# Graph network kernel: new three-engine split of the work in the attention aggregation, with a readability pass over prelude, scores, general attention and convolutions

A Trainium2 kernel in raw Bass, reviewed for correctness before it was run.

## The reference

~~~python
import numpy as np
import jax
import jax.numpy as jnp
def _softmax(x, axis=-1):
    return jax.nn.softmax(x, axis=axis)
def _gelu(x):
    return jax.nn.gelu(x, approximate=True)
def _silu(x):
    return jax.nn.silu(x)
def _sigmoid(x):
    return jax.nn.sigmoid(x)
def _layernorm(x, axis=-1, eps=1e-05):
    m = jnp.mean(x, axis=axis, keepdims=True)
    v = jnp.var(x, axis=axis, keepdims=True)
    return (x - m) / jnp.sqrt(v + eps)
def _scatter_add(tgt, idx, src, axis=0):
    return tgt.at[idx].add(src)
def _segment_sum(src, seg, n):
    return jax.ops.segment_sum(src, seg, n)
kernel_name = 'mk_gnn_preln_d2_gnn_r16_4d0414'
def setup_inputs(seed: int=0):
    np.random.seed(seed)
    _w = jnp.asarray
    def _rec_inputs():
        import jax
        import jax.numpy as jnp
        _gk = jax.random.key(seed)
        x = -0.000202 + 1 * jax.random.normal(jax.random.fold_in(_gk, 1), (6250, 128), jnp.float32)
        src = jax.random.randint(jax.random.fold_in(_gk, 2), (200000,), 0, 6250, jnp.int32)
        dst = jax.random.randint(jax.random.fold_in(_gk, 3), (200000,), 0, 6250, jnp.int32)
        _o = jnp.argsort(dst, stable=True)
        src = src[_o]
        dst = dst[_o]
        return (x, src, dst)
    x, src, dst = _rec_inputs()
    def _L0_gnn_setup():
        import jax, jax.numpy as jnp
        import numpy as np
        N, E = (3125, 50000)
        IN_F, OUT_F, H = (128, 128, 10)
        DH = 13
        def _layer_norm(x, w, b):
            mu = jnp.mean(x, axis=-1, keepdims=True)
            var = jnp.var(x, axis=-1, keepdims=True)
            return (x - mu) * jax.lax.rsqrt(var + 1e-05) * w + b
        key = jax.random.key(seed)
        ks = jax.random.split(key, 12)
        s = 0.05
        return {'h': jax.random.normal(ks[0], (N, IN_F), jnp.float32), 'src': jax.random.randint(ks[1], (E,), 0, N, jnp.int32), 'dst': jax.random.randint(ks[2], (E,), 0, N, jnp.int32), 'ln1_w': jnp.ones((IN_F,), jnp.float32), 'ln1_b': jnp.zeros((IN_F,), jnp.float32), 'W_att': jax.random.normal(ks[3], (IN_F, H * DH), jnp.float32) * s, 'hr_w': jax.random.normal(ks[4], (H * DH, OUT_F), jnp.float32) * s, 'hr_b': jnp.zeros((OUT_F,), jnp.float32), 'in_w': jnp.ones((OUT_F,), jnp.float32), 'in_b': jnp.zeros((OUT_F,), jnp.float32), 'w1': jax.random.normal(ks[5], (OUT_F, 4 * OUT_F), jnp.float32) * s, 'b1': jnp.zeros((4 * OUT_F,), jnp.float32), 'w2': jax.random.normal(ks[6], (4 * OUT_F, OUT_F), jnp.float32) * s, 'b2': jnp.zeros((OUT_F,), jnp.float32)}
    _L0_gnn_all = _L0_gnn_setup()
    _L0_gnn_in = {k: v for k, v in _L0_gnn_all.items() if k in ('ln1_w', 'ln1_b', 'W_att', 'hr_w', 'hr_b', 'in_w', 'in_b', 'w1', 'b1', 'w2', 'b2')}
    del _L0_gnn_all
    def _L1_gnn_setup():
        import jax, jax.numpy as jnp
        import numpy as np
        N_NODES = 6250
        N_EDGES = 37500
        D = 128
        EPS = 1e-05
        def _gcn_conv(x, src, dst, W, b, n_nodes):
            h = x @ W
            loops = jnp.arange(n_nodes, dtype=src.dtype)
            s = jnp.concatenate([src, loops])
            d = jnp.concatenate([dst, loops])
            deg = jax.ops.segment_sum(jnp.ones_like(d, dtype=h.dtype), d, num_segments=n_nodes)
            dis = jnp.where(deg > 0, jax.lax.rsqrt(deg), 0.0)
            norm = dis[s] * dis[d]
            msg = h[s] * norm[:, None]
            out = jax.ops.segment_sum(msg, d, num_segments=n_nodes)
            return out + b
        def _batch_norm(x, gamma, beta):
            mean = jnp.mean(x, axis=0)
            var = jnp.mean(jnp.square(x - mean), axis=0)
            return (x - mean) * jax.lax.rsqrt(var + EPS) * gamma + beta
        key = jax.random.key(seed)
        ks = jax.random.split(key, 16)
        glorot = lambda k, i, o: jax.random.normal(k, (i, o), jnp.float32) * np.sqrt(2.0 / (i + o))
        return {'x': jax.random.normal(ks[0], (N_NODES, D), jnp.float32), 'edge_src': jax.random.randint(ks[1], (N_EDGES,), 0, N_NODES, jnp.int32), 'edge_dst': jax.random.randint(ks[2], (N_EDGES,), 0, N_NODES, jnp.int32), 'W1': glorot(ks[3], D, D), 'b1': jnp.zeros((D,), jnp.float32), 'g1': jnp.ones((D,), jnp.float32), 'be1': jnp.zeros((D,), jnp.float32), 'W2': glorot(ks[4], D, D), 'b2': jnp.zeros((D,), jnp.float32), 'g2': jnp.ones((D,), jnp.float32), 'be2': jnp.zeros((D,), jnp.float32), 'W3': glorot(ks[5], D, D), 'b3': jnp.zeros((D,), jnp.float32)}
    _L1_gnn_all = _L1_gnn_setup()
    _L1_gnn_in = {k: v for k, v in _L1_gnn_all.items() if k in ('W1', 'b1', 'g1', 'be1', 'W2', 'b2', 'g2', 'be2', 'W3', 'b3')}
    del _L1_gnn_all
    return {'x': x, 'src': src, 'dst': dst, 'L0_gnn_ln1_w': _L0_gnn_in['ln1_w'], 'L0_gnn_ln1_b': _L0_gnn_in['ln1_b'], 'L0_gnn_W_att': _L0_gnn_in['W_att'], 'L0_gnn_hr_w': _L0_gnn_in['hr_w'], 'L0_gnn_hr_b': _L0_gnn_in['hr_b'], 'L0_gnn_in_w': _L0_gnn_in['in_w'], 'L0_gnn_in_b': _L0_gnn_in['in_b'], 'L0_gnn_w1': _L0_gnn_in['w1'], 'L0_gnn_b1': _L0_gnn_in['b1'], 'L0_gnn_w2': _L0_gnn_in['w2'], 'L0_gnn_b2': _L0_gnn_in['b2'], 'L1_gnn_W1': _L1_gnn_in['W1'], 'L1_gnn_b1': _L1_gnn_in['b1'], 'L1_gnn_g1': _L1_gnn_in['g1'], 'L1_gnn_be1': _L1_gnn_in['be1'], 'L1_gnn_W2': _L1_gnn_in['W2'], 'L1_gnn_b2': _L1_gnn_in['b2'], 'L1_gnn_g2': _L1_gnn_in['g2'], 'L1_gnn_be2': _L1_gnn_in['be2'], 'L1_gnn_W3': _L1_gnn_in['W3'], 'L1_gnn_b3': _L1_gnn_in['b3']}
def reference(x, src, dst, L0_gnn_ln1_w, L0_gnn_ln1_b, L0_gnn_W_att, L0_gnn_hr_w, L0_gnn_hr_b, L0_gnn_in_w, L0_gnn_in_b, L0_gnn_w1, L0_gnn_b1, L0_gnn_w2, L0_gnn_b2, L1_gnn_W1, L1_gnn_b1, L1_gnn_g1, L1_gnn_be1, L1_gnn_W2, L1_gnn_b2, L1_gnn_g2, L1_gnn_be2, L1_gnn_W3, L1_gnn_b3):
    import jax
    import jax.numpy as jnp
    def _L0_gnn_ref(h, src, dst, ln1_w, ln1_b, W_att, hr_w, hr_b, in_w, in_b, w1, b1, w2, b2):
        import jax, jax.numpy as jnp
        import numpy as np
        N, E = (3125, 50000)
        IN_F, OUT_F, H = (128, 128, 10)
        DH = 13
        def _layer_norm(x, w, b):
            mu = jnp.mean(x, axis=-1, keepdims=True)
            var = jnp.var(x, axis=-1, keepdims=True)
            return (x - mu) * jax.lax.rsqrt(var + 1e-05) * w + b
        n = h.shape[0]
        hn = _layer_norm(h, ln1_w, ln1_b)
        h_skip = hn
        ft = (hn @ W_att).reshape(n, H, DH)
        ft_s = ft[src]
        ft_d = ft[dst]
        scores = jnp.einsum('ehd,ehd->eh', ft_s, ft_d) / jnp.sqrt(jnp.float32(DH))
        m = jax.ops.segment_max(scores, dst, num_segments=n)
        ex = jnp.exp(scores - m[dst])
        z = jax.ops.segment_sum(ex, dst, num_segments=n)
        a = ex / z[dst]
        agg = jax.ops.segment_sum(ft_s * a[:, :, None], dst, num_segments=n)
        out = jax.nn.elu(agg)
        out = out.reshape(n, H * DH) @ hr_w + hr_b
        out = out + h_skip
        out = _layer_norm(out, in_w, in_b)
        skip2 = out
        out = jax.nn.elu(out @ w1 + b1)
        out = jax.nn.elu(out @ w2 + b2)
        return out + skip2
    def _L1_gnn_ref(x, edge_src, edge_dst, W1, b1, g1, be1, W2, b2, g2, be2, W3, b3):
        import jax, jax.numpy as jnp
        import numpy as np
        N_NODES = 6250
        N_EDGES = 37500
        D = 128
        EPS = 1e-05
        def _gcn_conv(x, src, dst, W, b, n_nodes):
            h = x @ W
            loops = jnp.arange(n_nodes, dtype=src.dtype)
            s = jnp.concatenate([src, loops])
            d = jnp.concatenate([dst, loops])
            deg = jax.ops.segment_sum(jnp.ones_like(d, dtype=h.dtype), d, num_segments=n_nodes)
            dis = jnp.where(deg > 0, jax.lax.rsqrt(deg), 0.0)
            norm = dis[s] * dis[d]
            msg = h[s] * norm[:, None]
            out = jax.ops.segment_sum(msg, d, num_segments=n_nodes)
            return out + b
        def _batch_norm(x, gamma, beta):
            mean = jnp.mean(x, axis=0)
            var = jnp.mean(jnp.square(x - mean), axis=0)
            return (x - mean) * jax.lax.rsqrt(var + EPS) * gamma + beta
        n = x.shape[0]
        h = _gcn_conv(x, edge_src, edge_dst, W1, b1, n)
        h = jax.nn.relu(_batch_norm(h, g1, be1))
        h = _gcn_conv(h, edge_src, edge_dst, W2, b2, n)
        h = jax.nn.relu(_batch_norm(h, g2, be2))
        h = jax.nn.relu(_gcn_conv(h, edge_src, edge_dst, W3, b3, n))
        h = _gcn_conv(h, edge_src, edge_dst, W3, b3, n)
        return h
    h = jnp.maximum(_layernorm(x, axis=-1), 0.0)
    x = x + _L0_gnn_ref(h, src, dst, L0_gnn_ln1_w, L0_gnn_ln1_b, L0_gnn_W_att, L0_gnn_hr_w, L0_gnn_hr_b, L0_gnn_in_w, L0_gnn_in_b, L0_gnn_w1, L0_gnn_b1, L0_gnn_w2, L0_gnn_b2)
    h = jnp.maximum(_layernorm(x, axis=-1), 0.0)
    x = x + _L1_gnn_ref(h, src, dst, L1_gnn_W1, L1_gnn_b1, L1_gnn_g1, L1_gnn_be1, L1_gnn_W2, L1_gnn_b2, L1_gnn_g2, L1_gnn_be2, L1_gnn_W3, L1_gnn_b3)
    return x
_drawn_inputs = setup_inputs
def setup_inputs(seed=0):
    import zlib
    import numpy as np
    out = dict(_drawn_inputs(seed))
    spreads = {'L0_gnn_ln1_w': (1.0, 0.2),
     'L0_gnn_ln1_b': (0.0, 0.1),
     'L0_gnn_hr_b': (0.0, 0.1),
     'L0_gnn_in_w': (1.0, 0.2),
     'L0_gnn_in_b': (0.0, 0.1),
     'L0_gnn_b1': (0.0, 0.1),
     'L0_gnn_b2': (0.0, 0.1),
     'L1_gnn_b1': (0.0, 0.8),
     'L1_gnn_g1': (1.0, 0.6),
     'L1_gnn_be1': (0.0, 0.8),
     'L1_gnn_b2': (0.0, 0.8),
     'L1_gnn_g2': (1.0, 0.575),
     'L1_gnn_be2': (0.0, 0.648),
     'L1_gnn_b3': (0.0, 0.1)}
    factors = {'L1_gnn_W1': 8.0, 'L1_gnn_W2': 7.198}
    for name, (base, spread) in spreads.items():
        noise = np.random.default_rng([zlib.crc32(name.encode()), seed]).standard_normal(out[name].shape)
        drawn = base * np.exp(spread * noise) if base else spread * noise
        out[name] = jnp.asarray(drawn.astype(out[name].dtype))
    for name, factor in factors.items():
        out[name] = (out[name] * factor).astype(out[name].dtype)
    return out
~~~

## The kernel before

This version passed the check below.

Parts that the change does not touch are left out, as marked.

~~~python
import concourse.bass as bass
from concourse import mybir
from concourse.alu_op_type import AluOpType as ALU
from contextlib import ExitStack
F32 = mybir.dt.float32
BF16 = mybir.dt.bfloat16
FP16 = mybir.dt.float16
I32 = mybir.dt.int32
ACT = mybir.ActivationFunctionType
AX = mybir.AxisListType
ds = bass.ds
P = 128
D = 128
N = 6250
E = 200000
NT = -(-N // P)
NP = NT * P
N_LAST = N - (NT - 1) * P
H, DH = 10, 13
HD = H * DH
BATCH = 7
NB = NT // BATCH
BW = BATCH * D
GC = 8
GE = GC * P
NG = -(-E // GE)
EP = NG * GE
EJ = EP // P
SUB = 32
NS = NP // SUB
HALF = SUB // 2
NH = NP // HALF
SC = 6
SW = SC * P
STRIP = NT * SUB
KEYS = NT * HALF
TC = 35
TW = TC * P
COARSE = 56
FRONT = 16
EX = -(-(E + TW) // (16 * P)) * 16 * P
EXJ = EX // P
KS = 1024.0
NOWHERE = NP
TAB = NP + P
NEG = -1.0e38
EPS = 1e-5
FORCE_GENERAL = 0.5
UN = 4
GRP = 512
NGR = NP // GRP
SPG = GRP // SUB
CHUNKS = [(0, 16), (16, 16), (32, 17)]
CMAX = 17
def gnn_program(nc, t):
    out = t["out"]
    dram = lambda name, shape, dt: nc.dram_tensor(name, shape, dt).ap()
# ... lines 58 to 69 left out
    with top:
        def sb(name, shape, dt, on=top):
            return on.enter_context(nc.sbuf_tensor(name, shape, dt))
        def pb(name, shape, dt, on):
            return on.enter_context(nc.psum_tensor(name, shape, dt))
        held = []
        def sem(name):
            held.append(nc.alloc_semaphore(name))
# ... lines 78 to 132 left out
def prelude(nc, t, sb, pb, sem, g, ln_batch):
# ... lines 134 to 137 left out
    with ExitStack() as c:
# ... lines 139 to 187 left out
        def _(sp):
# ... lines 189 to 201 left out
            sp.dma_start(src_pad[E:EX].rearrange("(a b) -> a b", a=16),
                         fill_zero[:, 0:(EX - E) // 16]).then_inc(pads_out, 16)
            sp.dma_start(dst_pad[0:FRONT].rearrange("(a b) -> a b", a=1), fill_neg[:]).then_inc(pads_out, 16)
            sp.dma_start(ft_tab[NP:TAB, :], zero_f[:, 0:HD]).then_inc(pads_out, 16)
            sp.dma_start(edge_ft[EP:EX, :].rearrange("(p c) f -> p (c f)", p=P),
                         zero_f[:, 0:(EX - EP) // P * HD]).then_inc(pads_out, 16)
            sp.dma_start(edge_exp[EP:EX, :].rearrange("(p c) f -> p (c f)", p=P),
                         zero_f[:, 0:(EX - EP) // P * H]).then_inc(pads_out, 16)
            sp.wait_ge(pads_out, 8 * 16)
            sp.dma_start(dst_p[:], dst_pad[FRONT:FRONT + EX].rearrange("(p j) -> p j", p=P)).then_inc(lists_in, 16)
            sp.dma_start(src_p[:], src_pad.rearrange("(p j) -> p j", p=P)).then_inc(lists_in, 16)
            sp.dma_start(dst_s[:], dst_pad[FRONT:FRONT + EP].rearrange("(p j) -> p j", p=P)).then_inc(lists_in, 16)
            sp.dma_start(nxt_s[:], dst_pad[FRONT + 1:FRONT + 1 + EP].rearrange("(p j) -> p j", p=P)).then_inc(lists_in, 16)
            sp.dma_start(lasts[0:1, NG - 1:NG], dst_pad[FRONT + E - 1:FRONT + E].rearrange("(a b) -> a b", a=1)
                         ).then_inc(lists_in, 16)
            with nc.allow_non_contiguous_dma(reason="first and last destination of every group"):
                sp.dma_start(lasts[0:1, 0:NG - 1], dst_pad[FRONT:FRONT + EP].rearrange("(g e) -> e g", e=GE)[GE - 1:GE, 0:NG - 1]
                             ).then_inc(lists_in, 16)
                sp.dma_start(bases[0:1, :], dst_pad[FRONT:FRONT + EP].rearrange("(g e) -> e g", e=GE)[0:1, :]
                             ).then_inc(lists_in, 16)
            features["sync"](sp)
            sp.wait_ge(keys_made, 1)
            sp.dma_start(edge_key.rearrange("(p j) k -> p (j k)", p=P),
                         keys[:].rearrange("p j k -> p (j k)")).then_inc(keys_out, 16)
            sp.wait_ge(keys_out, 16)
        @block.vector
        def _(dve):
            link = Chain(dve, dve_chain)
            nc.vector.memset(x_sb[:, NT - 1, :], 0.0)
            nc.vector.memset(fill_no[:], NOWHERE)
            nc.vector.memset(fill_zero[:], 0)
            nc.vector.memset(fill_neg[:], -1)
# ... lines 234 to 239 left out
            features["vector"](dve)
            dve.wait_ge(lists_in, 16 * 7)
            nc.vector.tensor_single_scalar(hi[:], dst_p[:], 4, ALU.logical_shift_right)
            link(nc.vector.tensor_scalar(lo[:], src_p[:], 127, None, ALU.bitwise_and))
# ... lines 244 to 249 left out
            link(nc.vector.tensor_tensor(kf[:, 0, :], kf[:, 0, :], kf[:, 1, :], ALU.add))
            nc.vector.tensor_scalar(keys[:, :, 1], kf[:, 0, :], 1.0 / KS, None, ALU.mult).then_inc(keys_made, 1)
            nc.vector.tensor_copy(base_f[:], bases[:])
            link(nc.vector.tensor_copy(coarse[:], dst_s[:].rearrange("p (j c) -> p j c", c=COARSE)[:, :, 0]))
            J = EJ // COARSE
            link(nc.vector.tensor_tensor(below[:], coarse[:].unsqueeze(1).to_broadcast([P, NH + 1, J]),
                                         thr[:].unsqueeze(2).to_broadcast([P, NH + 1, J]), ALU.is_lt))
            nc.vector.tensor_reduce(below_n[:, 0:NH + 1], below[:], AX.X, ALU.add)
            link(nc.vector.tensor_tensor(falls[:], dst_s[:], nxt_s[:], ALU.is_gt))
            nc.vector.tensor_reduce(below_n[:, NH + 1:NH + 2], falls[:], AX.X, ALU.add).then_inc(counted, 1)
            dve.wait_ge(counts_summed, 1)
            link(nc.vector.tensor_scalar(start_f[:], cnt_ps[0:1, 0:NH + 1], -1.0, 0.0, ALU.add, ALU.max))
            link(nc.vector.tensor_scalar(start_f[:], start_f[:], float(COARSE), None, ALU.mult))
            nc.vector.tensor_copy(starts[:], start_f[:, 0:NH])
            nc.vector.tensor_copy(base_bc[:], base_ps[:, 0:NG])
            sp_ = lambda a, b: odd[:, a:b]
            PT = P // HALF
            nc.vector.tensor_copy(last_f[:], lasts[:])
            nc.vector.tensor_tensor(sp_(NG, NG + NH), start_f[:, 1:NH + 1], start_f[:, 0:NH], ALU.subtract)
            link(nc.vector.tensor_tensor(sp_(NG + NH, NG + NH + NT), start_f[:, PT:NH + 1:PT], start_f[:, 0:NH:PT], ALU.subtract))
            link(nc.vector.tensor_tensor(sp_(0, NG), last_f[:], base_f[:], ALU.subtract))
            link(nc.vector.tensor_scalar(sp_(0, NG), sp_(0, NG), float(P - 1), None, ALU.is_gt))
            nc.vector.tensor_scalar(sp_(NG, NG + NH), sp_(NG, NG + NH), float(SW - COARSE), None, ALU.is_gt)
            link(nc.vector.tensor_scalar(sp_(NG + NH, NG + NH + NT), sp_(NG + NH, NG + NH + NT), float(TW - COARSE), None, ALU.is_gt))
            link(nc.vector.tensor_reduce(irr_part[:], odd[:], AX.X, ALU.add))
            nc.vector.tensor_tensor(irr_part[:], irr_part[:], cnt_ps[0:1, NH + 1:NH + 2], ALU.add)
        @block.scalar
        def _(act):
            act.wait_ge(filled, 1)
            act.wait_ge(x_in, 16 * 7)
            features["scalar"](act)
        @block.tensor
        def _(pe):
            pe.wait_ge(pool_const, 1)
            features["tensor"](pe)
            pe.wait_ge(counted, 1)
            nc.tensor.matmul(cnt_ps[:, 0:NH + 2], ones[:], below_n[:], start=True, stop=True)
            nc.tensor.matmul(base_ps[:, 0:NG], ones[0:1, :], base_f[:], start=True, stop=True).then_inc(counts_summed, 1)
def layer_norm_stats(nc, dve, link, ln, rows, tick):
    for b in range(BATCH):
# ... lines 290 to 297 left out
def node_features(nc, t, sb, pb, sem, g, ln_batch, c):
# ... lines 299 to 368 left out
    def scalar(act):
# ... lines 370 to 377 left out
        def body(i, first, more):
            act.wait_ge(var2, i + 1)
            nc.scalar.activation(b_["sd"][:], b_["mv"][:, :, 1], ACT.Sqrt, bias=eps[:]).then_inc(sd2, 1)
            if more:
                rectify(i + 1)
# ... lines 383 to 406 left out
def scores_and_strips(nc, t, sb, pb, sem, g):
# ... lines 408 to 410 left out
    with ExitStack() as c:
# ... lines 412 to 428 left out
        dist_l = sb("dist_l", [P, SC, P], BF16, c)
        strip = sb("strip", [P, 2, NT, 2, HALF], BF16, c)
        bc_ps = pb("bc_ps", [P, 512], F32, c)
        adj_ps = [pb(f"adj_ps{q}", [P, 512], F32, c) for q in range(4)]
        ftd_ps = [pb(f"ftd_ps{q}", [P, 512], F32, c) for q in range(3)]
        iotas = sem("iotas")
        idx_in = [sem(f"idx_in{u}") for u in range(UN)]
        ek_in = [sem(f"ek_in{u}") for u in range(UN)]
        gathered = [sem(f"gathered{u}") for u in range(UN)]
        fts_out = [sem(f"fts_out{u}") for u in range(UN)]
        score_out = [sem(f"score_out{u}") for u in range(UN)]
        strip_out = [sem(f"strip_out{u}") for u in range(2)]
        rel_made, keys_done, bc_done, dist_done, ohdT_done, ftd_done, prod_done, score_done, adj_done, strip_done, kk_done, dist_l_done, ohl_done = (
            sem("sc_" + s) for s in ("rel_made", "keys_done", "bc_done", "dist_done", "ohdT_done", "ftd_done",
                                     "prod_done", "score_done", "adj_done", "strip_done", "kk_done", "dist_l_done", "ohl_done"))
        tick_pool, tick_sp = sem("sc_tick_pool"), sem("sc_tick_sp")
        QT = ((0, 25), (25, 24))
        block = c.enter_context(nc.Block())
        def steps(engine, body):
            for u in range(UN):
                body(u, 0, u, True, True)
            with engine.Fori(1, NG // UN - 1) as j:
                for u in range(UN):
                    body(j * UN + u, j, u, False, True)
            for u in range(UN):
                body(NG - UN + u, NG // UN - 1, u, False, u < UN - 1)
        def after(i, j, u, first):
# ... lines 456 to 459 left out
        def _(sp):
# ... lines 461 to 464 left out
            def store_scores(i, u):
                sp.wait_ge(score_done, i + 1)
                sp.dma_start(edge_score[ds(i * GE, GE), :].rearrange("(p c) h -> p (c h)", p=P), score[:, u, :]
                             ).then_inc(score_out[u], 16)
            def body(i, j, u, first, more):
                start = [sp.value_load(column(starts, n), min_val=0, max_val=E) for n in (2 * i, 2 * i + 1)]
                base = sp.value_load(column(bases, i), min_val=0, max_val=NP)
                if not first:
                    settle(sp, tick_sp)
                    store_rows(i - UN, j - 1, u)
                    sp.wait_ge(ftd_done, i - UN + 1)
                    settle(sp, tick_sp)
                    sp.wait_ge(adj_done, 2 * (i - UN + 1))
                    settle(sp, tick_sp)
                sp.dma_start(src_ix[:, u, :], src_pad[ds(i * GE, GE)].rearrange("(p c) -> p c", c=GC)
                             ).then_inc(idx_in[u], 16)
                sp.dma_start(dst_ix[:, u, :], dst_pad[ds(i * GE + FRONT, GE)].rearrange("(p c) -> p c", c=GC)
                             ).then_inc(idx_in[u], 16)
                sp.dma_start(win[:, u, :], ft_tab[ds(base, P), :]).then_inc(idx_in[u], 16)
                for a in range(2):
                    sp.dma_start(ek[:, u, a, :, :], edge_key[ds(start[a], SW), :].rearrange("(p c) k -> p c k", c=SC)
# ... lines 486 to 492 left out
            for u in range(UN):
                sp.wait_ge(fts_out[u], 16 * (NG // UN))
                sp.wait_ge(score_out[u], 16 * (NG // UN))
            for u in range(2):
                sp.wait_ge(strip_out[u], 16 * (NG // 2))
        @block.gpsimd
        def _(pool):
            nc.gpsimd.iota(key_i[:], [[1, KEYS]], base=0, channel_multiplier=0, allow_small_or_imprecise_dtypes=True)
            nc.gpsimd.iota(lo_iota[:], [[1, P]], base=0, channel_multiplier=0, allow_small_or_imprecise_dtypes=True)
            nc.gpsimd.iota(neg_p[:], [[0, 1]], base=0, channel_multiplier=-1, allow_small_or_imprecise_dtypes=True
                           ).then_inc(iotas, 1)
            def body(i, j, u, first, more):
                if not first:
                    pool.wait_ge(prod_done, i - UN + 1)
                    pool.wait_ge(fts_out[u], 16 * j)
                pool.wait_ge(idx_in[u], 48 * (j + 1))
# ... lines 509 to 515 left out
        def _(dve):
# ... lines 517 to 525 left out
            def one_hots(i, j, u, first):
# ... lines 527 to 530 left out
                for a in range(2):
                    nc.vector.scalar_tensor_tensor(kk[:, s, a, :], ek[:, u, a, :, 0], column(strip_no, 2 * i + a),
                                                   ek[:, u, a, :, 1], ALU.not_equal, ALU.add).then_inc(kk_done, 1)
                for k in range(SC):
                    nc.vector.tensor_scalar(ohl[:, s, 0, k, :], lo_iota[:], ek[:, u, 0, k, 2:3], None, ALU.is_equal)
                dve.wait_ge(kk_done, 2 * i + 2)
                for a in range(2):
                    for k in range(SC):
                        last = nc.vector.tensor_scalar(ohk[:, s, a, k, :], key_iota[:], kk[:, s, a, k:k + 1], None,
                                                       ALU.is_equal)
                    last.then_inc(keys_done, 1)
            def multiply(i, j, u, one, first):
                dve.wait_ge(gathered[u], 16 * GC * (j + 1))
                dve.wait_ge(ftd_done, i + 1)
                if not one:
                    dve.wait_ge(score_done, i)
                if not first:
                    dve.wait_ge(score_out[u], 16 * j)
                for q, n in ((0, 3), (1, 3), (2, 2)):
                    last = nc.vector.tensor_tensor(prod[:, 3 * q:3 * q + n, :],
                                                   ftd_ps[q][:, 0:n * HD].rearrange("p (b f) -> p b f", f=HD),
                                                   fts[u][:, 3 * q:3 * q + n, :], ALU.mult)
                last.then_inc(prod_done, 1)
                dve.wait_ge(prod_done, i + 1)
                nc.vector.tensor_reduce(score[:, u, :], prod[:].rearrange("p c (h d) -> p (c h) d", d=DH),
                                        AX.X, ALU.add).then_inc(score_done, 1)
            def body(i, j, u, first, more):
                if more:
# ... lines 559 to 579 left out
        def _(act):
            act.wait_ge(iotas, 2)
            def distances(i, a):
                act.wait_ge(bc_done, 2 * i + a + 1)
                nc.scalar.activation(dist[:, a * 512:(a + 1) * 512], bc_ps[:], ACT.Abs, bias=neg_p[:]
                                     ).then_inc(dist_done, 1)
            def destination_one_hot(i, u, first):
                act.wait_ge(dist_done, 2 * i + 2)
                if not (first and u < 2):
                    act.wait_ge(ftd_done, i - 1)
                nc.scalar.activation(ohdT[:, u % 2, :], dist[:], ACT.Relu, bias=1.0, scale=-1.0).then_inc(ohdT_done, 1)
            def source_one_hot(i, j, u, first):
                act.wait_ge(ek_in[u], 32 * (j + 1))
                if not (first and u == 0):
                    act.wait_ge(ohl_done, i)
                for k in range(SC):
                    last = nc.scalar.activation(dist_l[:, k, :], lo_iota[:], ACT.Abs, bias=ek[:, u, 1, k, 2:3], scale=-1.0)
                last.then_inc(dist_l_done, 1)
                if not (first and u < 2):
                    act.wait_ge(adj_done, 2 * (i - 1))
                act.wait_ge(dist_l_done, i + 1)
                nc.scalar.activation(ohl[:, u % 2, 1, :, :], dist_l[:], ACT.Relu, bias=1.0, scale=-1.0
                                     ).then_inc(ohl_done, 1)
            def copy_half(i, a, u):
                act.wait_ge(adj_done, 2 * i + a + 1)
                for q, (t0, m) in enumerate(QT):
                    last = nc.scalar.copy(strip[:, u % 2, t0:t0 + m, a, :],
                                          adj_ps[2 * a + q][:, 0:m * HALF].rearrange("p (t d) -> p t d", d=HALF))
                last.then_inc(strip_done, 1)
            def body(i, j, u, first, more):
                s = u % 2
                nxt = after(i, j, u, first)
                if more:
                    act.wait_ge(ohdT_done, i + 1)
                    distances(i + 1, 0)
                if not (first and u < 2):
# ... lines 616 to 621 left out
                copy_half(i, 1, u)
                act.wait_ge(strip_done, 2 * i + 2)
                act.dma_start(adj[ds(i, 1)].rearrange("a p s -> (a p) s"),
                              strip[:, s].rearrange("p t a d -> p (t a d)")).then_inc(strip_out[s], 16)
# ... lines 626 to 631 left out
        def _(pe):
            def spread(i, a, s):
                if a == 0:
                    pe.wait_ge(rel_made, i + 1)
                if a or not (isinstance(i, int) and i == 0):
                    pe.wait_ge(dist_done, 2 * i + a)
                for k in range(4):
                    last = nc.tensor.matmul(bc_ps[:, k * P:(k + 1) * P],
                                            rel[:, s, 4 * a + k:4 * a + k + 1].to_broadcast([P, P]), ident_bf[:],
                                            start=True, stop=True)
                last.then_inc(bc_done, 1)
            def count(i, a, q, s):
                t0, m = QT[q]
# ... lines 645 to 649 left out
            def body(i, j, u, first, more):
                s = u % 2
                one = first and u == 0
                for a in range(2):
                    pe.wait_ge(keys_done, 2 * i + a + 1)
                    if a:
                        pe.wait_ge(ohl_done, i + 1)
                    if not one:
                        pe.wait_ge(strip_done, 2 * i + a - 1)
                    count(i, a, 0, s)
                    if more:
# ... lines 661 to 673 left out
def softmax_numerators(nc, t, sb, pb, sem, g):
    dst_pad, edge_score, edge_exp, ident = (g[k] for k in ("dst_pad", "edge_score", "edge_exp", "ident"))
    Q = 4
    QJ = EJ // Q
    with ExitStack() as c:
# ... lines 679 to 711 left out
        def _(dve):
# ... lines 713 to 747 left out
            scan(carry[:, 0, :], step_[:, 1, :], step_[:, 0, :], NEG, False)
            scan(carry[:, 1, :], step_[:, 3, :], step_[:, 2, :], NEG, True).then_inc(carries, 1)
            dve.wait_ge(back, 1)
            link(nc.vector.tensor_copy(carry_p[:], back_ps[:, 0:2 * H].rearrange("p (k h) -> p k h", k=2)))
# ... lines 752 to 770 left out
                ins = nc.tensor.transpose(back_ps[:, k * H:(k + 1) * H], carry[:, k, :], ident[0:H, 0:H])
            ins.then_inc(back, 1)
        @block.scalar
        def _(act):
            for n, q in enumerate(reversed(range(Q))):
                act.wait_ge(diff, n + 1)
                piece = s_all[:, q * QJ:(q + 1) * QJ, :]
                nc.scalar.activation(piece, piece, ACT.Exp, scale=float(DH) ** -0.5).then_inc(expd, 1)
def aggregate(nc, t, sb, pb, sem, g):
    dst_pad, edge_ft, edge_exp, starts, agg_sb, dis_col, ones, irr_part, irregular = (g[k] for k in (
        "dst_pad", "edge_ft", "edge_exp", "starts", "agg_sb", "dis_col", "ones", "irr_part", "irregular"))
    W = HD + H + 1
    CP = 10
    CA = 10
    with ExitStack() as c:
        rows = sb("ag_rows", [P, 2, TC, HD], F32, c)
        ex = sb("ag_ex", [P, 2, TC, H], F32, c)
        dst = sb("ag_dst", [P, 2, TC], I32, c)
        rel = sb("ag_rel", [P, 2, TC], F32, c)
        terms = sb("ag_terms", [P, 2, TC, W], F32, c)
        oh = sb("ag_oh", [P, 2, TC, P], F32, c)
        dist = sb("ag_dist", [P, CA, P], F32, c)
        iota = sb("ag_iota", [P, P], F32, c)
        neg_iota = sb("ag_neg_iota", [P, P], F32, c)
        tile_no = sb("ag_tile_no", [P, NT], F32, c)
        z = sb("ag_z", [P, H], F32, c)
# ... lines 797 to 804 left out
        LINKS = 3
# ... lines 806 to 814 left out
        def _(sp):
            def body(i, j, s, first):
# ... lines 817 to 824 left out
                sp.dma_start(ex[:, s, :, :].rearrange("p c h -> p (c h)"),
                             edge_exp[ds(start, TW), :].rearrange("(p c) h -> p (c h)", c=TC)).then_inc(in_[s], 16)
                sp.dma_start(rows[:, s, :, :].rearrange("p c f -> p (c f)"),
                             edge_ft[ds(start, TW), :].rearrange("(p c) f -> p (c f)", c=TC)).then_inc(in_[s], 16)
            steps(sp, body)
        @block.gpsimd
# ... lines 831 to 923 left out
def general_attention(nc, t, sb, pb, sem, g):
    src_pad, dst_pad, ft_tab, edge_score, max_tab, agg_sb, dis_col, ident, irregular = (g[k] for k in (
        "src_pad", "dst_pad", "ft_tab", "edge_score", "max_tab", "agg_sb", "dis_col", "ident", "irregular"))
    W = HD + H + 1
    NCH = EP // P
    with ExitStack() as c:
# ... lines 930 to 968 left out
        def gather(pool, out, table, idx):
            nc.gpsimd.indirect_dma_start(out[:], None, table, bass.IndirectOffsetOnAxis(idx[:, 0:1], 0)
                                         ).then_inc(s["rows_in"], 16)
        @block.sync
        def _(sp):
            flag = sp.value_load(irregular[0:1, 0:1], min_val=0, max_val=1)
            with sp.If(flag):
                with sp.Fori(0, NCH) as i:
                    index_loads(sp, i, i + 1)
                    wait(sp, "tick_sp", s["score_made"], i + 1)
                    sp.dma_start(edge_score[ds(i * P, P), :], score[:]).then_inc(s["score_out"], 16)
                    wait(sp, "tick_sp", s["score_out"], 16 * (i + 1))
                sp.wait_ge(s["chunk_over"], NCH + 1)
                sp.dma_start(max_tab[0:NP, :].rearrange("(t p) h -> p t h", p=P), most[:]).then_inc(s["max_out"], 16)
                sp.dma_start(max_tab[NP:TAB, :], zero[:]).then_inc(s["max_out"], 16)
# ... lines 984 to 988 left out
        def _(pool):
            flag = pool.value_load(irregular[0:1, 0:1], min_val=0, max_val=1)
            with pool.If(flag):
# ... lines 992 to 995 left out
                with pool.Fori(0, NCH) as i:
                    wait(pool, "tick_pool", s["idx_in"], 32 * (i + 1))
                    gather(pool, a_rows, ft_tab, six)
                    gather(pool, b_rows, ft_tab, dix)
                pool.wait_ge(s["max_out"], 32)
                settle(pool, s["tick_pool"])
                with pool.Fori(0, NCH) as i:
                    wait(pool, "tick_pool", s["idx_in"], 32 * (i + NCH + 1))
                    gather(pool, a_rows, ft_tab, six)
                    gather(pool, m_rows, max_tab, dix)
        @block.vector
        def _(dve):
            flag = dve.value_load(irregular[0:1, 0:1], min_val=0, max_val=1)
            with dve.If(flag):
# ... lines 1010 to 1012 left out
                nc.vector.memset(acc[:], 0.0)
                nc.vector.memset(most[:], NEG).then_inc(s["first"], 1)
                dve.wait_ge(s["first"], 1)
                dve.sem_inc(s["chunk_over"], 1)
                PER = 3
                with dve.Fori(0, NCH) as i:
                    ch = Chain(dve, s["wch"], i * PER)
                    wait(dve, "tick_dve", s["rows_in"], 32 * (i + 1))
                    ch(nc.vector.tensor_tensor(prod[:], a_rows[:], b_rows[:], ALU.mult))
                    ch(nc.vector.tensor_reduce(score[:], prod[:].rearrange("p (h d) -> p h d", d=DH), AX.X, ALU.add))
                    nc.vector.tensor_copy(dstf[:], dix[:]).then_inc(s["score_made"], 1)
                    wait(dve, "tick_dve", s["spread_ps"], i + 1)
                    flat = lambda v: v[:].rearrange("p a b e -> p (a b) e")[:, 0:H + 1, :]
                    ch(nc.vector.tensor_copy(flat(spread), flat(spread_ps)))
                    settle(dve, s["tick_dve"])
                    with dve.Fori(0, NT) as k:
                        link = Chain(dve, s["vch"], (i * NT + k) * 4)
                        col = spread[:].rearrange("p a b e -> p (a b) e")
                        link(nc.vector.tensor_scalar(mask[:], col[:, H, :], node_no[:, ds(k, 1)], NEG, ALU.not_equal, ALU.mult))
                        link(nc.vector.tensor_tensor(masked[:], col[:, 0:H, :], mask[:].unsqueeze(1).to_broadcast([P, H, P]), ALU.add))
                        link(nc.vector.tensor_reduce(top[:], masked[:], AX.X, ALU.max))
                        now = most[:, ds(k, 1), :].rearrange("p a h -> p (a h)")
                        link(nc.vector.tensor_tensor(now, now, top[:], ALU.max))
                    dve.wait_ge(s["score_out"], 16 * (i + 1))
                    dve.sem_inc(s["chunk_over"], 1)
                with dve.Fori(0, NCH) as i:
                    wait(dve, "tick_dve", s["rows_in"], 32 * (i + NCH + 1))
                    wait(dve, "tick_dve", s["score_in"], 16 * (i + 1))
                    nc.vector.tensor_copy(dstf[:], dix[:])
                    nc.vector.tensor_tensor(score[:], score[:], m_rows[:], ALU.subtract).then_inc(s["diff"], 1)
                    wait(dve, "tick_dve", s["exp"], i + 1)
                    ch = Chain(dve, s["wch"], NCH * PER + i)
# ... lines 1045 to 1048 left out
                    with dve.Fori(0, NT) as k:
                        n = i * NT + k
                        link = Chain(dve, s["vch"], NCH * NT * 4 + n * 2)
                        link(nc.vector.tensor_scalar(rel[:], dstf[:], tile_no[:, ds(k, 1)], None, ALU.subtract))
                        nc.vector.tensor_scalar(oh[:], iota[:], rel[:], None, ALU.is_equal).then_inc(s["oh"], 1)
                        wait(dve, "tick_dve", s["sum_ps"], n + 1)
                        now = acc[:, ds(k, 1), :].rearrange("p a w -> p (a w)")
# ... lines 1056 to 1069 left out
        def _(act):
            flag = act.value_load(irregular[0:1, 0:1], min_val=0, max_val=1)
            with act.If(flag):
# ... lines 1073 to 1076 left out
                act.wait_ge(s["deg"], 1)
                nc.scalar.activation(root[:], dis_col[:], ACT.Sqrt, bias=1.0).then_inc(s["root"], 1)
        @block.tensor
        def _(pe):
            flag = pe.value_load(irregular[0:1, 0:1], min_val=0, max_val=1)
            with pe.If(flag):
# ... lines 1083 to 1089 left out
                with pe.Fori(0, NCH) as i:
                    with pe.Fori(0, NT) as k:
                        wait(pe, "tick_pe", s["oh"], i * NT + k + 1)
                        nc.tensor.matmul(sum_ps[:, 0:W], oh[:], terms[:], start=True, stop=True).then_inc(s["sum_ps"], 1)
def node_update(nc, t, sb, pb, sem, g, ln_batch):
    agg_sb, hn_dram, x_sb, ident, ones, eps, hT = (g[k] for k in (
        "agg_sb", "hn_dram", "x_sb", "ident", "ones", "eps", "hT"))
    F = 4 * D
    BH = BW // 2
    R3 = HD + 1 - P
    with ExitStack() as c:
# ... lines 1101 to 1159 left out
        def _(dve):
# ... lines 1161 to 1163 left out
            FIRST, SECOND = 7, 10
# ... lines 1165 to 1371 left out
def convolutions(nc, t, sb, pb, sem, g):
# ... lines 1373 to 1375 left out
    NCH = EP // P
    L = 4
    with ExitStack() as c:
# ... lines 1379 to 1381 left out
        W = sb("cv_W", [D, L, D], F32, c)
# ... lines 1383 to 1397 left out
        six = sb("cv_six", [P, 1], I32, c)
        dix = sb("cv_dix", [P, 1], I32, c)
        rows = sb("cv_rows", [P, 3, D], BF16, c)
        dstf = sb("cv_dstf", [P, 1], F32, c)
        rel = sb("cv_rel", [P, 1], F32, c)
        oh = sb("cv_oh", [P, P], BF16, c)
        iota = sb("cv_iota", [P, P], F32, c)
        tile_no = sb("cv_tile_no", [P, NT], F32, c)
        w_ps = [pb(f"cv_w_ps{u}", [P, 2, 512], F32, c) for u in range(2)]
        acc = [pb(f"cv_acc{s}", [D, GRP], F32, c) for s in range(2)]
        names = ("par_in", "const", "row_ps", "row", "staged", "w_ps", "hs", "first_part", "split", "acc",
                 "y", "vch", "dch", "var", "sd", "ready", "out_ps", "sum", "tick", "tick_pe", "tick_sp",
                 "tick_pool", "iotas", "table_out", "idx_in", "rows_in", "chunk_over", "oh", "part_ps", "gch", "fch", "loop_free")
        s = {n: sem("cv_" + n) for n in names}
        cnt_in = [sem(f"cv_cnt_in{q}") for q in range(3)]
        acc_read = [sem(f"cv_acc_read{u}") for u in range(2)]
        uses = (NGR // 2 + 1, NGR // 2)
        cnt_used = [sem(f"cv_cnt_used{q}") for q in range(3)]
        out_done = [sem(f"cv_out{u}") for u in range(2)]
        NGA = NGR + 1
        LW = NP - NGR * GRP
        block = c.enter_context(nc.Block())
        def in_pairs(engine, ahead, step):
            ahead(0, 0)
            with engine.Fori(0, NB // 2) as m:
# ... lines 1423 to 1427 left out
        def _(sp):
            for l, name in enumerate(("W1", "W2", "W3", "W3")):
                sp.dma_start(W[:, l, :], t["L1_gnn_" + name]).then_inc(s["par_in"], 16)
            with nc.allow_non_contiguous_dma(reason="vectors, one value per partition"):
                col = lambda n: t["L1_gnn_" + n].rearrange("(d a) -> d a", a=1)
                for l, name in enumerate(("b1", "b2", "b3", "b3")):
                    sp.dma_start(bias[:, l:l + 1], col(name)).then_inc(s["par_in"], 16)
                for l in range(2):
                    sp.dma_start(gam[:, l:l + 1], col(f"g{l + 1}")).then_inc(s["par_in"], 16)
                    sp.dma_start(bet[:, l:l + 1], col(f"be{l + 1}")).then_inc(s["par_in"], 16)
            flag = sp.value_load(irregular[0:1, 0:1], min_val=0, max_val=1)
            with sp.Fori(0, L) as l:
              with sp.If(flag):
                sp.wait_ge(s["split"], (l + 1) * NB + 2)
                settle(sp, s["tick_sp"])
                for r in range(3):
                    sp.dma_start(parts_tab.rearrange("(t p) (r d) -> p t r d", p=P, r=3)[:, :, r, :], parts[:, r, :, :]
                                 ).then_inc(s["table_out"], 16)
                sp.wait_ge(s["table_out"], 48 * (l + 1))
                settle(sp, s["tick_sp"])
                with sp.Fori(0, NCH) as i:
                    sp.wait_ge(s["chunk_over"], l * NCH + i + 1)
                    settle(sp, s["tick_sp"])
                    sp.dma_start(six[:], src_pad[ds(i * P, P)].rearrange("(p c) -> p c", c=1)).then_inc(s["idx_in"], 16)
                    sp.dma_start(dix[:], dst_pad[ds(i * P + FRONT, P)].rearrange("(p c) -> p c", c=1)
                                 ).then_inc(s["idx_in"], 16)
              with sp.Else():
                with sp.Fori(0, NGR) as i:
                    for q, (b0, n) in enumerate(CHUNKS):
                        sp.wait_ge(cnt_used[q], l * NGA + i + 1)
                        sp.dma_start(cnt[q][:, :, 0:n * SUB], adj[ds(i * SPG, SPG), :, b0 * SUB:(b0 + n) * SUB]
                                     .rearrange("t p s -> p t s")).then_inc(cnt_in[q], 16)
                for q, (b0, n) in enumerate(CHUNKS):
                    sp.wait_ge(cnt_used[q], l * NGA + NGR + 1)
                    sp.dma_start(cnt[q][:, 0:LW // SUB, 0:n * SUB], adj[NGR * SPG:NS, :, b0 * SUB:(b0 + n) * SUB]
                                 .rearrange("t p s -> p t s")).then_inc(cnt_in[q], 16)
            with sp.Fori(0, NB // 2) as m:
                for u in range(2):
                    sp.wait_ge(s["sum"], 2 * m + u + 3)
                    sp.dma_start(out[ds((2 * m + u) * BW, BW), :].rearrange("(b p) d -> p b d", p=P), hs[u][:]
                                 ).then_inc(out_done[u], 16)
            sp.wait_ge(s["sum"], NB + 2)
            sp.dma_start(out[(NB - 1) * BW:(NT - 1) * P, :].rearrange("(b p) d -> p b d", p=P), hs[0][:, 0:BATCH - 1, :]
                         ).then_inc(out_done[0], 16)
            sp.dma_start(out[(NT - 1) * P:N, :], hs[0][0:N_LAST, BATCH - 1, :]).then_inc(out_done[0], 16)
            sp.wait_ge(out_done[0], 16 * (NB // 2 + 2))
            sp.wait_ge(out_done[1], 16 * (NB // 2))
        @block.gpsimd
        def _(pool):
            nc.gpsimd.iota(iota[:], [[1, P]], base=0, channel_multiplier=0, allow_small_or_imprecise_dtypes=True)
            nc.gpsimd.iota(tile_no[:], [[P, NT]], base=0, channel_multiplier=0, allow_small_or_imprecise_dtypes=True
                           ).then_inc(s["iotas"], 1)
            flag = pool.value_load(irregular[0:1, 0:1], min_val=0, max_val=1)
            with pool.If(flag):
                with pool.Fori(0, L * NCH) as i:
                    pool.wait_ge(s["idx_in"], 32 * (i + 1))
                    settle(pool, s["tick_pool"])
                    nc.gpsimd.indirect_dma_start(rows[:].rearrange("p r d -> p (r d)"), None, parts_tab,
                                                 bass.IndirectOffsetOnAxis(six[:, 0:1], 0)).then_inc(s["rows_in"], 16)
        @block.vector
        def _(dve):
            flag = dve.value_load(irregular[0:1, 0:1], min_val=0, max_val=1)
            dve.wait_ge(s["iotas"], 1)
            for u in range(2):
                dve.sem_inc(acc_read[u], 1)
# ... lines 1493 to 1506 left out
            PER = 3
            with dve.Fori(0, L) as l:
                def split(k, u):
                    n = l * NB + k
                    ch = Chain(dve, s["vch"], n * PER)
# ... lines 1512 to 1515 left out
                    ch(nc.vector.tensor_tensor(res[:], res[:], part(1), ALU.subtract))
                    nc.vector.tensor_copy(part(2), res[:]).then_inc(s["split"], 1)
                    dve.wait_ge(s["split"], n + 3)
                in_pairs(dve, lambda k, u: None, split)
                settle(dve, s["tick"])
# ... lines 1521 to 1711 left out
_INS = ['x', 'src', 'dst', 'L0_gnn_ln1_w', 'L0_gnn_ln1_b', 'L0_gnn_W_att', 'L0_gnn_hr_w', 'L0_gnn_hr_b',
        'L0_gnn_in_w', 'L0_gnn_in_b', 'L0_gnn_w1', 'L0_gnn_b1', 'L0_gnn_w2', 'L0_gnn_b2', 'L1_gnn_W1', 'L1_gnn_b1',
        'L1_gnn_g1', 'L1_gnn_be1', 'L1_gnn_W2', 'L1_gnn_b2', 'L1_gnn_g2', 'L1_gnn_be2', 'L1_gnn_W3', 'L1_gnn_b3']
def kernel(**inputs):
# ... lines 1716 to 1721 left out
    for name in _INS:
        a = _np.ascontiguousarray(inputs[name])
        arrays[f"in_{name}"] = a
        aps[name] = nc.dram_tensor(f"in_{name}", a.shape, _mybir.dt.from_np(a.dtype), kind="ExternalInput").ap()
    aps["out"] = nc.dram_tensor("out_0", (6250, 128), _mybir.dt.float32, kind="ExternalOutput").ap()
# ... lines 1727 to 1730 left out
~~~

## The change

The aggregation builds 35 one-hot blocks per trip, shared between ScalarE and VectorE, and 35 blocks of products, shared between GpSimd and VectorE. The constants CP and CA rise from 10 and 10 to 12 and 14, which leaves VectorE 23 product blocks and 21 one-hot blocks instead of 25 of each, since it also has other work in that phase. The rest is tidying: slices of `odd` get names, the grouped destination view is bound once, long lines are wrapped, and the If/Else inside the layer loop of the convolutions is indented normally.

~~~diff
--- before.py
+++ after.py
@@ -210,16 +210,16 @@
             sp.wait_ge(pads_out, 8 * 16)
             sp.dma_start(dst_p[:], dst_pad[FRONT:FRONT + EX].rearrange("(p j) -> p j", p=P)).then_inc(lists_in, 16)
             sp.dma_start(src_p[:], src_pad.rearrange("(p j) -> p j", p=P)).then_inc(lists_in, 16)
             sp.dma_start(dst_s[:], dst_pad[FRONT:FRONT + EP].rearrange("(p j) -> p j", p=P)).then_inc(lists_in, 16)
-            sp.dma_start(nxt_s[:], dst_pad[FRONT + 1:FRONT + 1 + EP].rearrange("(p j) -> p j", p=P)).then_inc(lists_in, 16)
+            sp.dma_start(nxt_s[:], dst_pad[FRONT + 1:FRONT + 1 + EP].rearrange("(p j) -> p j", p=P)
+                         ).then_inc(lists_in, 16)
             sp.dma_start(lasts[0:1, NG - 1:NG], dst_pad[FRONT + E - 1:FRONT + E].rearrange("(a b) -> a b", a=1)
                          ).then_inc(lists_in, 16)
             with nc.allow_non_contiguous_dma(reason="first and last destination of every group"):
-                sp.dma_start(lasts[0:1, 0:NG - 1], dst_pad[FRONT:FRONT + EP].rearrange("(g e) -> e g", e=GE)[GE - 1:GE, 0:NG - 1]
-                             ).then_inc(lists_in, 16)
-                sp.dma_start(bases[0:1, :], dst_pad[FRONT:FRONT + EP].rearrange("(g e) -> e g", e=GE)[0:1, :]
-                             ).then_inc(lists_in, 16)
+                of_group = dst_pad[FRONT:FRONT + EP].rearrange("(g e) -> e g", e=GE)
+                sp.dma_start(lasts[0:1, 0:NG - 1], of_group[GE - 1:GE, 0:NG - 1]).then_inc(lists_in, 16)
+                sp.dma_start(bases[0:1, :], of_group[0:1, :]).then_inc(lists_in, 16)
             features["sync"](sp)
             sp.wait_ge(keys_made, 1)
             sp.dma_start(edge_key.rearrange("(p j) k -> p (j k)", p=P),
                          keys[:].rearrange("p j k -> p (j k)")).then_inc(keys_out, 16)
@@ -261,17 +261,17 @@
             link(nc.vector.tensor_scalar(start_f[:], cnt_ps[0:1, 0:NH + 1], -1.0, 0.0, ALU.add, ALU.max))
             link(nc.vector.tensor_scalar(start_f[:], start_f[:], float(COARSE), None, ALU.mult))
             nc.vector.tensor_copy(starts[:], start_f[:, 0:NH])
             nc.vector.tensor_copy(base_bc[:], base_ps[:, 0:NG])
-            sp_ = lambda a, b: odd[:, a:b]
             PT = P // HALF
+            spans, strips, tiles = odd[:, 0:NG], odd[:, NG:NG + NH], odd[:, NG + NH:NG + NH + NT]
             nc.vector.tensor_copy(last_f[:], lasts[:])
-            nc.vector.tensor_tensor(sp_(NG, NG + NH), start_f[:, 1:NH + 1], start_f[:, 0:NH], ALU.subtract)
-            link(nc.vector.tensor_tensor(sp_(NG + NH, NG + NH + NT), start_f[:, PT:NH + 1:PT], start_f[:, 0:NH:PT], ALU.subtract))
-            link(nc.vector.tensor_tensor(sp_(0, NG), last_f[:], base_f[:], ALU.subtract))
-            link(nc.vector.tensor_scalar(sp_(0, NG), sp_(0, NG), float(P - 1), None, ALU.is_gt))
-            nc.vector.tensor_scalar(sp_(NG, NG + NH), sp_(NG, NG + NH), float(SW - COARSE), None, ALU.is_gt)
-            link(nc.vector.tensor_scalar(sp_(NG + NH, NG + NH + NT), sp_(NG + NH, NG + NH + NT), float(TW - COARSE), None, ALU.is_gt))
+            nc.vector.tensor_tensor(strips, start_f[:, 1:NH + 1], start_f[:, 0:NH], ALU.subtract)
+            link(nc.vector.tensor_tensor(tiles, start_f[:, PT:NH + 1:PT], start_f[:, 0:NH:PT], ALU.subtract))
+            link(nc.vector.tensor_tensor(spans, last_f[:], base_f[:], ALU.subtract))
+            link(nc.vector.tensor_scalar(spans, spans, float(P - 1), None, ALU.is_gt))
+            nc.vector.tensor_scalar(strips, strips, float(SW - COARSE), None, ALU.is_gt)
+            link(nc.vector.tensor_scalar(tiles, tiles, float(TW - COARSE), None, ALU.is_gt))
             link(nc.vector.tensor_reduce(irr_part[:], odd[:], AX.X, ALU.add))
             nc.vector.tensor_tensor(irr_part[:], irr_part[:], cnt_ps[0:1, NH + 1:NH + 2], ALU.add)
         @block.scalar
         def _(act):
@@ -437,11 +437,13 @@
         gathered = [sem(f"gathered{u}") for u in range(UN)]
         fts_out = [sem(f"fts_out{u}") for u in range(UN)]
         score_out = [sem(f"score_out{u}") for u in range(UN)]
         strip_out = [sem(f"strip_out{u}") for u in range(2)]
-        rel_made, keys_done, bc_done, dist_done, ohdT_done, ftd_done, prod_done, score_done, adj_done, strip_done, kk_done, dist_l_done, ohl_done = (
+        (rel_made, keys_done, bc_done, dist_done, ohdT_done, ftd_done, prod_done, score_done, adj_done, strip_done,
+         kk_done, dist_l_done, ohl_done) = (
             sem("sc_" + s) for s in ("rel_made", "keys_done", "bc_done", "dist_done", "ohdT_done", "ftd_done",
-                                     "prod_done", "score_done", "adj_done", "strip_done", "kk_done", "dist_l_done", "ohl_done"))
+                                     "prod_done", "score_done", "adj_done", "strip_done", "kk_done", "dist_l_done",
+                                     "ohl_done"))
         tick_pool, tick_sp = sem("sc_tick_pool"), sem("sc_tick_sp")
         QT = ((0, 25), (25, 24))
         block = c.enter_context(nc.Block())
         def steps(engine, body):
@@ -592,9 +594,10 @@
                 act.wait_ge(ek_in[u], 32 * (j + 1))
                 if not (first and u == 0):
                     act.wait_ge(ohl_done, i)
                 for k in range(SC):
-                    last = nc.scalar.activation(dist_l[:, k, :], lo_iota[:], ACT.Abs, bias=ek[:, u, 1, k, 2:3], scale=-1.0)
+                    last = nc.scalar.activation(dist_l[:, k, :], lo_iota[:], ACT.Abs, bias=ek[:, u, 1, k, 2:3],
+                                                scale=-1.0)
                 last.then_inc(dist_l_done, 1)
                 if not (first and u < 2):
                     act.wait_ge(adj_done, 2 * (i - 1))
                 act.wait_ge(dist_l_done, i + 1)
@@ -779,10 +782,10 @@
 def aggregate(nc, t, sb, pb, sem, g):
     dst_pad, edge_ft, edge_exp, starts, agg_sb, dis_col, ones, irr_part, irregular = (g[k] for k in (
         "dst_pad", "edge_ft", "edge_exp", "starts", "agg_sb", "dis_col", "ones", "irr_part", "irregular"))
     W = HD + H + 1
-    CP = 10
-    CA = 10
+    CP = 12
+    CA = 14
     with ExitStack() as c:
         rows = sb("ag_rows", [P, 2, TC, HD], F32, c)
         ex = sb("ag_ex", [P, 2, TC, H], F32, c)
         dst = sb("ag_dst", [P, 2, TC], I32, c)
@@ -1027,10 +1030,12 @@
                     settle(dve, s["tick_dve"])
                     with dve.Fori(0, NT) as k:
                         link = Chain(dve, s["vch"], (i * NT + k) * 4)
                         col = spread[:].rearrange("p a b e -> p (a b) e")
-                        link(nc.vector.tensor_scalar(mask[:], col[:, H, :], node_no[:, ds(k, 1)], NEG, ALU.not_equal, ALU.mult))
-                        link(nc.vector.tensor_tensor(masked[:], col[:, 0:H, :], mask[:].unsqueeze(1).to_broadcast([P, H, P]), ALU.add))
+                        link(nc.vector.tensor_scalar(mask[:], col[:, H, :], node_no[:, ds(k, 1)], NEG, ALU.not_equal,
+                                                     ALU.mult))
+                        link(nc.vector.tensor_tensor(masked[:], col[:, 0:H, :],
+                                                     mask[:].unsqueeze(1).to_broadcast([P, H, P]), ALU.add))
                         link(nc.vector.tensor_reduce(top[:], masked[:], AX.X, ALU.max))
                         now = most[:, ds(k, 1), :].rearrange("p a h -> p (a h)")
                         link(nc.vector.tensor_tensor(now, now, top[:], ALU.max))
                     dve.wait_ge(s["score_out"], 16 * (i + 1))
@@ -1406,9 +1411,10 @@
         w_ps = [pb(f"cv_w_ps{u}", [P, 2, 512], F32, c) for u in range(2)]
         acc = [pb(f"cv_acc{s}", [D, GRP], F32, c) for s in range(2)]
         names = ("par_in", "const", "row_ps", "row", "staged", "w_ps", "hs", "first_part", "split", "acc",
                  "y", "vch", "dch", "var", "sd", "ready", "out_ps", "sum", "tick", "tick_pe", "tick_sp",
-                 "tick_pool", "iotas", "table_out", "idx_in", "rows_in", "chunk_over", "oh", "part_ps", "gch", "fch", "loop_free")
+                 "tick_pool", "iotas", "table_out", "idx_in", "rows_in", "chunk_over", "oh", "part_ps",
+                 "gch", "fch", "loop_free")
         s = {n: sem("cv_" + n) for n in names}
         cnt_in = [sem(f"cv_cnt_in{q}") for q in range(3)]
         acc_read = [sem(f"cv_acc_read{u}") for u in range(2)]
         uses = (NGR // 2 + 1, NGR // 2)
@@ -1436,32 +1442,32 @@
                     sp.dma_start(gam[:, l:l + 1], col(f"g{l + 1}")).then_inc(s["par_in"], 16)
                     sp.dma_start(bet[:, l:l + 1], col(f"be{l + 1}")).then_inc(s["par_in"], 16)
             flag = sp.value_load(irregular[0:1, 0:1], min_val=0, max_val=1)
             with sp.Fori(0, L) as l:
-              with sp.If(flag):
-                sp.wait_ge(s["split"], (l + 1) * NB + 2)
-                settle(sp, s["tick_sp"])
-                for r in range(3):
-                    sp.dma_start(parts_tab.rearrange("(t p) (r d) -> p t r d", p=P, r=3)[:, :, r, :], parts[:, r, :, :]
-                                 ).then_inc(s["table_out"], 16)
-                sp.wait_ge(s["table_out"], 48 * (l + 1))
-                settle(sp, s["tick_sp"])
-                with sp.Fori(0, NCH) as i:
-                    sp.wait_ge(s["chunk_over"], l * NCH + i + 1)
+                with sp.If(flag):
+                    sp.wait_ge(s["split"], (l + 1) * NB + 2)
                     settle(sp, s["tick_sp"])
-                    sp.dma_start(six[:], src_pad[ds(i * P, P)].rearrange("(p c) -> p c", c=1)).then_inc(s["idx_in"], 16)
-                    sp.dma_start(dix[:], dst_pad[ds(i * P + FRONT, P)].rearrange("(p c) -> p c", c=1)
-                                 ).then_inc(s["idx_in"], 16)
-              with sp.Else():
-                with sp.Fori(0, NGR) as i:
+                    for r in range(3):
+                        sp.dma_start(parts_tab.rearrange("(t p) (r d) -> p t r d", p=P, r=3)[:, :, r, :], parts[:, r, :, :]
+                                     ).then_inc(s["table_out"], 16)
+                    sp.wait_ge(s["table_out"], 48 * (l + 1))
+                    settle(sp, s["tick_sp"])
+                    with sp.Fori(0, NCH) as i:
+                        sp.wait_ge(s["chunk_over"], l * NCH + i + 1)
+                        settle(sp, s["tick_sp"])
+                        sp.dma_start(six[:], src_pad[ds(i * P, P)].rearrange("(p c) -> p c", c=1)).then_inc(s["idx_in"], 16)
+                        sp.dma_start(dix[:], dst_pad[ds(i * P + FRONT, P)].rearrange("(p c) -> p c", c=1)
+                                     ).then_inc(s["idx_in"], 16)
+                with sp.Else():
+                    with sp.Fori(0, NGR) as i:
+                        for q, (b0, n) in enumerate(CHUNKS):
+                            sp.wait_ge(cnt_used[q], l * NGA + i + 1)
+                            sp.dma_start(cnt[q][:, :, 0:n * SUB], adj[ds(i * SPG, SPG), :, b0 * SUB:(b0 + n) * SUB]
+                                         .rearrange("t p s -> p t s")).then_inc(cnt_in[q], 16)
                     for q, (b0, n) in enumerate(CHUNKS):
-                        sp.wait_ge(cnt_used[q], l * NGA + i + 1)
-                        sp.dma_start(cnt[q][:, :, 0:n * SUB], adj[ds(i * SPG, SPG), :, b0 * SUB:(b0 + n) * SUB]
+                        sp.wait_ge(cnt_used[q], l * NGA + NGR + 1)
+                        sp.dma_start(cnt[q][:, 0:LW // SUB, 0:n * SUB], adj[NGR * SPG:NS, :, b0 * SUB:(b0 + n) * SUB]
                                      .rearrange("t p s -> p t s")).then_inc(cnt_in[q], 16)
-                for q, (b0, n) in enumerate(CHUNKS):
-                    sp.wait_ge(cnt_used[q], l * NGA + NGR + 1)
-                    sp.dma_start(cnt[q][:, 0:LW // SUB, 0:n * SUB], adj[NGR * SPG:NS, :, b0 * SUB:(b0 + n) * SUB]
-                                 .rearrange("t p s -> p t s")).then_inc(cnt_in[q], 16)
             with sp.Fori(0, NB // 2) as m:
                 for u in range(2):
                     sp.wait_ge(s["sum"], 2 * m + u + 3)
                     sp.dma_start(out[ds((2 * m + u) * BW, BW), :].rearrange("(b p) d -> p b d", p=P), hs[u][:]
~~~

## The check

The check is the build for the chip, then a run in the instruction-level simulator with its race detector on. The run must end, and the outputs must be finite and agree with the reference within bounds. The ways it can end:

A. it passes
B. a data race: two accesses to the same memory (SBUF, PSUM or DRAM) that nothing orders, a PSUM bank conflict among them
C. a semaphore race: a wait that different increments can meet, or an increment or clear that is not ordered with a wait and can change what the wait sees
D. deadlock or hang: instructions wait on each other for ever, whether the build finds the cycle, the simulator stops, or the run times out
E. NaN or inf turns up in an output or on the way
F. wrong values: finite, but they differ from the reference by more than the check allows
G. a read of memory that was never written or still holds another tile's data, or an access out of bounds
H. the build refuses the kernel: no space, an operand or instruction that the hardware rules do not allow, or a check of the builder such as low-precision accumulation
I. the chip stops the program with an error

## The review, before the run

**Only two edits change the emitted program: `CP = 12` and `CA = 14`.** The other hunks were checked for being the same program.

**SBUF space.** The one visible allocation that depends on the constants is `dist = sb("ag_dist", [P, CA, P], F32, c)`. It grows from 5120 to 7168 bytes per partition.

- The visible buffers of the phase are `rows` 36400, `ex` 2800, `dst` and `rel` 560, `terms` 2·35·141·4 = 39480, `oh` 35840, `dist` 7168, the two iotas 1024, and `tile_no` and `z` 236. That is about 123.5 kB.
- Outside the phase, `x_sb` is likely 25 kB, `agg_sb` about 25.5 kB, `hT` at most 25 kB if already live in fp32, and small tables about 6 to 7 kB. The worst guess is near 205.5 kB.
- The Trainium skill's SBUF page gives about 208 KiB usable, or 212,992 bytes. Roughly 7 kB remains for the hidden allocations after `z`, which must then be small.
- The prelude, which passed, holds lists of 1600 words, `below` with 393·28 entries and `zero_f`. It looks at least as large, so the persistent part is probably smaller than this guess.

**Coverage of the 35 blocks.** 35 − 14 = 21 of the `TC = 35` one-hot blocks and 35 − 12 = 23 of the product blocks are left for VectorE. The split stays positive. If the ranges are written through CP, CA and TC, every block of `oh` is still written before the matmuls read it. A hard-coded 10 in the unseen body could leave blocks unwritten; nothing visible suggests one.

**Semaphores of the aggregation.** `LINKS = 3` is the per-trip chain count and does not mention the split. The sibling phase puts the increment on the last instruction of a run (`last.then_inc(dist_l_done, 1)`), so longer runs keep the same totals. The aggregation body itself is not shown, so this is inferred.

**Reuse of `dist`.** It is single-buffered scratch and its declaration scales with CA. A two-pass Abs then Relu of 14·128 = 1792 elements is an ordinary ScalarE length. More blocks add no new reader.

**Numerics.** Relu(1 − |difference|) on integers in fp32 gives exactly 0 or 1, as does `is_equal`. Moving blocks between engines should leave the sums unchanged.

**Prelude.** `spans`, `strips` and `tiles` are `odd[:, 0:NG]`, `[NG:NG+NH]` and `[NG+NH:NG+NH+NT]`, the ranges the lambda produced. Instruction order and the placement of `link` match line by line. `of_group` is the same view sliced twice. The DMAs on `lists_in` still number seven, matching `dve.wait_ge(lists_in, 16 * 7)`.

**Scores.** The tuple unpacks 13 names from 13 strings in the same order. Only a line break changed in the Abs call.

**General attention.** The `mask` and `masked` calls are wrapped with identical operands.

**Convolutions.** The If branch still holds the `split` wait, three table stores, the `table_out` wait, and the chunk loop with both index loads inside. The Else branch holds the `NGR` loop, then the tail loop outside that loop but inside Else. The waits `l * NGA + i + 1` and `l * NGA + NGR + 1` are unchanged, and the tail width is LW = 6272 − 6144 = 128, or four strips. The semaphore tuple keeps every name.

**PSUM.** No visible bank, shape or accumulation flag changes. GpSimd receives more product blocks in SBUF, and the destination is still `terms`.

**Least trust:** the unseen body of `aggregate`, both for a buried assumption about 10 and 10 and for the last 2 kB of SBUF. The space estimate closes with margin, and the declared constants suggest the ranges follow them.

Chances: A 92%, B 1%, C 1%, D 1%, E 0.5%, F 1%, G 1%, H 2%, I 0.5%.

Forecast: A.

## The result

The version passed the check.

## Which parts matter

Each of these was run through the same check:

- the change without its part at lines 214 to 214 (from `sp.dma_start(nxt_s[:], dst_pad[FRONT + 1:FRONT + 1 + EP].rearrange("(p`) of the kernel before: passed the check
- the change without its part at lines 218 to 273 (from `sp.dma_start(lasts[0:1, 0:NG - 1], dst_pad[FRONT:FRONT + EP].rearrange`) of the kernel before: passed the check
- the change without its part at lines 1410 to 1463 (from `"tick_pool", "iotas", "table_out", "idx_in", "rows_in", "chunk_over", `) of the kernel before: passed the check

## Why

The run of the whole change passed, and so did three runs that each left one part out. None of the three removed `CP = 12` and `CA = 14`, so the new split was in all four passing runs. The 10 and 10 split passed with the version before.

**The scratch buffer of the aggregation.** `dist = sb("ag_dist", [P, CA, P], F32, c)` takes its middle size from CA, so it grows from 10·128·4 = 5120 to 14·128·4 = 7168 bytes per partition. The extra 2048 bytes fitted, since the build accepted the kernel. The slip here would be a declared size of 10 with 14 blocks written through it, which would run past the tensor; or a few kilobytes more in a phase with less room, which the build would refuse. Neither was run.

**Coverage of the blocks.** `TC = 35`, and 35 − 14 = 21 one-hot blocks and 35 − 12 = 23 product blocks are left for VectorE, where the old split left 25 of each. A block that no engine wrote would leave `oh` there holding NaN, if that memory was never written, or what an earlier phase left in it. The outputs were finite and agreed with the reference, so a missing block is very unlikely if the regular branch was taken. That the ranges are written through CP, CA and TC, and that CP belongs to GpSimd and CA to ScalarE, is inferred from the names and from the size of `dist`; the printed lines do not prove it.

**The slices of `odd`.** With NG = 196, NH = 392 and NT = 49, `spans`, `strips` and `tiles` cover 0 to 196, 196 to 588 and 588 to 637, as the lambda did. The strided operands of `tiles`, `start_f[:, PT:NH + 1:PT]` and `start_f[:, 0:NH:PT]`, give 49 elements each with PT = 8. The in-place line `link(nc.vector.tensor_scalar(spans, spans, float(P - 1), None, ALU.is_gt))` still follows a linked subtract. Losing that `link` would take away the order between a write and the read after it (not run).

**The list loads.** Seven DMAs still signal `lists_in`, against `dve.wait_ge(lists_in, 16 * 7)`. With one increment lost, VectorE would wait for ever (not run).

**The indentation in the convolutions.** NGR is 12, NGA is 13 and LW is 128. The main loop waits for `l * NGA + i + 1`, and the tail waits once per chunk for `l * NGA + NGR + 1`. The new text keeps the tail loop beside the `NGR` loop and inside `Else`. One level deeper, it would ask for a count of 13 in the first trip of layer 0, after a single main load from each chunk, and would probably hang. One level shallower, it would also run after the `If` branch. Neither was run.

**Wrapped lines.** The 13 semaphore names still meet 13 strings in the same order, and the operands of the wrapped calls are unchanged.

**What stays open.** Without the reformatting at lines 214, 218 to 273 or 1410 to 1463 the kernel passes as well, which fits text that emits the same program but does not prove it. The result does not say which branch `irregular` chose. Sixteen nodes receive about 512 edges on average against a limit of 712, and 128 nodes about 4096 against 4424, so the regular branch looks likely. In that case the reformatted lines of the general attention and of the `If` branch were built but not executed. No run shows whether 12 and 14 are faster.

## On a chip

The pass does not show that the new split gains time: the Trainium skill's SBUF page says that GpSimd shares an SBUF port pair with VectorE, as an exclusive lock when VectorE runs in a 2-port mode, so the better balance has to be measured on a chip. That GpSimd takes the CP blocks is inferred from the code.

## The review in hindsight

The forecast was right. The deciding step was to sort the hunks: "Only two edits change the emitted program". After that the review checked that the declared buffer follows the constant and that 35 − 14 = 21 and 35 − 12 = 23 leave positive shares, and it compared the rest range by range and count by count.

The statement on space, "The space estimate closes with margin", is stronger than its base. Part of the sum was a guess about persistent buffers, and the review itself named the space among the places of least trust. The build settled that point.

One thing was not asked: whether the reformatted `If` branch and the general attention would execute at all on these inputs. The thresholds `float(SW - COARSE)` and `float(TW - COARSE)`, set against the mean edge counts, suggest that they would not, so, apart from the build, the comparison of the text had to carry those hunks.

## What to carry to other kernels

When a constant that splits work between engines changes, check that every buffer sized for a share takes its size from that constant, that the remaining share stays positive, and that the added bytes still fit beside the live tensors. In a cleanup, compare ranges, instruction order and increment counts, and follow each re-indented loop with the real wait values. A run executes only the branch that the inputs take, so reformatted code under a runtime flag has to be compared by eye or run with inputs that take its branch.
